# A change to a kernel

A Trainium2 kernel in raw Bass for eight cores. Each change is traced through the code before it is run; then its result is given, and at the end why.

## The inputs

From the reference program:

~~~python
kernel_name = 'mk_prb_d1_jaxref_1024_55f674'
~~~

The reference program's inputs, by name, type and shape, before any split over the cores:

~~~text
L0_attn_inputs: float32 [4, 8192, 1024]
L0_attn_W1: float32 [1024, 2048]
L0_attn_b1: float32 [2048]
L0_attn_W2: float32 [1024, 1024]
L0_attn_b2: float32 [1024]
L0_attn_conv_shared_weight: float32 [16, 15]
L0_ffn_w1: float32 [4096, 1024]
L0_ffn_conv_w: float32 [4096, 1, 3]
L0_ffn_conv_b: float32 [4096]
L0_ffn_w2: float32 [1024, 4096]
~~~

## The kernel

This version passes the check below.

~~~python
import numpy as np
import ml_dtypes
from contextlib import ExitStack
import concourse.bass as bass
import concourse.mybir as mybir
from concourse.bass_utils import run_bass_kernel_spmd
F32 = mybir.dt.float32
BF16 = mybir.dt.bfloat16
FP8 = mybir.dt.float8e4
I32 = mybir.dt.int32
Alu = mybir.AluOpType
Act = mybir.ActivationFunctionType
AX = mybir.AxisListType
D = 1024
E2 = 2048
HID = 4096
KC = 8
NH = 16
NK = 15
CORE_T = 4096
PADL = 128
HALO = 128
IN_T = PADL + CORE_T + HALO
NT = 33
NO = 32
NX = 4
TW = 142
MAGIC = 12582912.0
RSQ = 1597463007.0
WIN = 256
NW = 16
HC = 32
STEPS = NW * HC
FW = 8 + WIN + 8
LAG = 14
C_MX, C_S2 = 6, 8
RND0 = 12
NU = 64
SLOTS = 4
MU_STEP = 5
QU_STEP = 4
QU_FROM = 15
def bg_units(p):
    if 0 <= p and p * MU_STEP < NU:
        return [("mu", u) for u in range(p * MU_STEP, min(NU, (p + 1) * MU_STEP))]
    if p >= QU_FROM and (p - QU_FROM) * QU_STEP < NU:
        i = (p - QU_FROM) * QU_STEP
        return [("qu", u) for u in range(i, min(NU, i + QU_STEP))]
    return []
def build_nc():
    nc = bass.Bass("TRN2", target_bir_lowering=False)
    ap = lambda name, shape, dt, kind: nc.dram_tensor(name, shape, dt, kind=kind).ap()
    x_h = ap("xin", [IN_T, D], F32, "ExternalInput")
    W1_h = ap("W1", [D, E2], F32, "ExternalInput")
    b1_h = ap("b1r", [128, 512], F32, "ExternalInput")
    W2_h = ap("W2", [D, D], F32, "ExternalInput")
    b2b_h = ap("b2b", [128, D], F32, "ExternalInput")
    csw_h = ap("cswr", [128, NH * NK], F32, "ExternalInput")
    w1T_h = ap("fw1t", [D, HID], F32, "ExternalInput")
    cw_h = ap("fcw", [128, HC * 3], F32, "ExternalInput")
    cb_h = ap("fcb", [128, HC], F32, "ExternalInput")
    w2T_h = ap("fw2t", [HID, D], F32, "ExternalInput")
    idb_h = ap("identb", [128, 128], BF16, "ExternalInput")
    out_h = ap("out", [CORE_T, D], F32, "ExternalOutput")
    scr_n = ap("scr_n", [NT + 1, 128, D], BF16, "Internal")
    scr_r = ap("scr_r", [CORE_T, D], F32, "Internal")
    scr_T = ap("scr_T", [NH, 143 * 128], BF16, "Internal")
    ctx = ExitStack()
    ps = lambda name, shape, dt: ctx.enter_context(nc.psum_tensor(name, shape, dt))
    sem = lambda name: ctx.enter_context(nc.semaphore(name))
    sbk = lambda c, name, shape, dt=F32: c.enter_context(nc.sbuf_tensor(name, shape, dt))
    sb = lambda name, shape, dt=F32: sbk(ctx, name, shape, dt)
    q1 = sb("q1", [128, KC * HID], FP8)
    q2 = sb("q2", [128, HC * D], FP8)
    idb = sb("idb", [128, 128], BF16)
    idf = sb("idf", [128, 128])
    cwc = sb("cw_c", [128, HC * 3])
    cbc = sb("cb_c", [128, HC])
    qsum = sb("qsum", [128, 2 * 64])
    qsc = sb("qsc", [128, 8])
    rsp = sb("rsp", [128, 6], BF16)
    rspt = sb("rspt", [128, 4])
    onesb = sb("onesb", [128, 128], BF16)
    nTw = sb("nTw", [128, 2 * KC * FW], BF16)
    ca = ExitStack()
    sa = lambda name, shape, dt=F32: sbk(ca, name, shape, dt)
    W1s = sa("W1s", [128, KC * E2], BF16)
    xn = sa("xn", [128, D])
    xnT = sa("xnT", [128, 2 * D], BF16)
    xnb = sa("xnb", [128, D], BF16)
    nbf = sa("nbf", [128, D], BF16)
    nT = sa("nT", [128, 2 * D], BF16)
    sg = sa("sg", [128, 2 * 512])
    stg = sa("stg", [128, SLOTS * D])
    W2s = sa("W2s", [128, KC * D], BF16)
    convT = sa("convT", [128, KC * WIN], BF16)
    xglu = sa("xglu", [128, 5 * D], BF16)
    Tz = sa("Tz", [128, NH * TW], BF16)
    b2b = sa("b2b_c", [128, D])
    xr = sa("xr", [128, NX * D])
    rt = sa("rt", [128, 2 * D])
    brow = sa("brow", [128, 512], BF16)
    bsel = sa("bsel", [128, 4 * 128], BF16)
    lnc = sa("lnc", [128, 2 * 24])
    ca.close()
    cf = ExitStack()
    sf = lambda name, shape, dt=F32: sbk(cf, name, shape, dt)
    tapA = sf("tapA", [128, 3 * WIN])
    y4 = sf("y4", [128, 2 * 4 * WIN])
    ab4 = sf("ab4", [128, 2 * 4 * WIN])
    mx = sf("mx", [128, 4 * WIN])
    mf = sf("mf", [128, WIN])
    srow = sf("srow", [128, WIN])
    s2b = sf("s2b", [128, 2 * WIN])
    fcol = sf("fcol", [128, 16])
    h2a = sf("h2a", [128, HC * WIN])
    h2b = sf("h2b", [128, HC * WIN])
    n2T = sf("n2T", [128, 2 * HC * 128], BF16)
    qt = sf("qt", [128, 2 * D])
    ro = sf("ro", [128, 2 * D])
    cf.close()
    h2 = [h2a, h2b]
    bk = [ps(f"bk{i}", [128, 512], F32) for i in range(6)]
    bT = ps("bT", [128, 1024], BF16)
    bC = ps("bC", [128, 512], F32)
    bTf = bT[:].bitcast(F32)
    q1f = q1[:].bitcast(F32)
    q2f = q2[:].bitcast(F32)
    land = [q1f[:, i * D:(i + 1) * D] for i in range(8)] + [q2f[:, i * D:(i + 1) * D] for i in range(8)]
    fex = rt[:, 0:240]
    fmx = rt[:, 240:256]
    bcol = rt[:, 256:260]
    b1f = rt[:, D:D + 512]
    b1m = rt[:, D + 512:2 * D]
    zero = convT[:, 0:1144]
    f15 = convT[:, 1144:1144 + NH * NK]
    f1bank = [bk[0], bk[1], bk[2]]
    f2bank = [(bk[3], bk[4]), (bk[5], bTf)]
    d_c = sem("d_const")
    d_cw = sem("d_cw_consts")
    d_z = sem("d_zeros")
    d_t1 = sem("d_filter_stored")
    d_t2 = sem("d_toeplitz")
    d_w1 = [[sem(f"d_W1_{s}_{i}") for i in range(KC)] for s in range(2)]
    d_w2 = [sem(f"d_W2_{i}") for i in range(KC)]
    d_x = [sem(f"d_x{i}") for i in range(NX)]
    d_r = [sem("d_r0"), sem("d_r1")]
    d_n = [sem("d_n0"), sem("d_n1")]
    d_bg = [sem(f"d_stage{i}") for i in range(SLOTS)]
    d_nw = [sem("d_win0"), sem("d_win1")]
    d_rl = [sem("d_resid0"), sem("d_resid1")]
    d_xa = [sem("d_x_added0"), sem("d_x_added1")]
    d_o = [sem("d_out0"), sem("d_out1")]
    p_set = sem("p_memsets")
    p_rs = sem("p_rstd")
    p_ch = sem("p_chain")
    p_q = sem("p_h_scaled")
    a_exp = sem("a_exp")
    a_w1 = sem("a_W1_cast")
    a_w2 = sem("a_W2_cast")
    a_xb = sem("a_xn_bf16")
    a_xT = sem("a_xnT")
    a_sg = [sem("a_gate0"), sem("a_gate1")]
    a_cT = sem("a_convT")
    a_abs = sem("a_abs_sum")
    a_t = sem("a_w_scaled")
    a_q = sem("a_w_ternary")
    a_A = sem("a_tap_mid")
    a_h = sem("a_silu")
    a_ab = sem("a_abs_h")
    a_s2 = sem("a_s2b")
    v_ch = sem("v_chain")
    v_fs = sem("v_filter_shifted")
    v_f = sem("v_filter")
    v_br = sem("v_bias_rows")
    v_w1 = sem("v_W1_cast")
    v_bn = sem("v_stats")
    v_xn = sem("v_xn")
    v_n = sem("v_n_bf16")
    v_nT = sem("v_nT")
    v_gl = [sem("v_glu0"), sem("v_glu1")]
    v_r = sem("v_attn")
    v_cl = sem("v_w_clipped")
    v_sp = sem("v_scale_split")
    v_qs = sem("v_scales")
    v_B = sem("v_tap_left")
    v_Y = sem("v_taps")
    v_m = sem("v_running_max")
    v_fo = sem("v_max_folded")
    v_sr = sem("v_scale_rows")
    v_q = sem("v_h_rounded")
    v_o = sem("v_out")
    t_x = sem("t_xnT")
    t_n = sem("t_nT")
    t_w = [sem("t_W1_set0"), sem("t_W1_set1")]
    t_cv = sem("t_conv")
    t_o = sem("t_W2")
    t_sc = sem("t_scale_sum")
    t_f1 = sem("t_ffn1")
    t_mx = sem("t_maxT")
    t_s2 = sem("t_scaleT")
    t_f2 = sem("t_ffn2")
    xs = lambda p: xr[:, (p % NX) * D:(p % NX + 1) * D]
    xv = lambda t: t.rearrange("p (k c) -> p k c", k=KC)
    def conv_use(p, u):
        return 4 * ((p - 3) // 2) + u + 1
    def is_conv(p):
        return p % 2 == 1 and 3 <= p <= 33
    def is_w2(p):
        return p % 2 == 0 and 4 <= p <= 34
    def sp_n(e, p):
        e.wait_ge(v_nT, p + 1)
        e.dma_start(out=scr_n[p + 1], in_=nT[:, (p % 2) * D:(p % 2 + 1) * D]).then_inc(d_n[p % 2], 16)
    def sp_r(e, t):
        e.wait_ge(v_r, 2 * t + 2)
        e.dma_start(out=scr_r[t * 128:(t + 1) * 128, :], in_=rt[:, (t % 2) * D:(t % 2 + 1) * D]).then_inc(d_r[t % 2], 16)
    def sp_x(e, p):
        if p >= NX:
            e.wait_ge(v_xn, p - NX + 1)
        e.dma_start(out=xs(p), in_=x_h[PADL + 128 * p:PADL + 128 * (p + 1), :]).then_inc(d_x[p % NX], 16)
    def w1_load(e, s, kc):
        e.dma_start(out=land[s * KC + kc].rearrange("p (h c) -> p h c", h=2),
                    in_=W1_h[kc * 128:(kc + 1) * 128, :].rearrange("p (h c) -> p h c", h=2)[:, :, s * 512:(s + 1) * 512]
                    ).then_inc(d_w1[s][kc], 16)
    def sp_win(e, w):
        if w >= 2:
            e.wait_ge(t_f1, HC * (w - 1))
        nw = nTw[:, (w % 2) * KC * FW:(w % 2 + 1) * KC * FW].rearrange("p (k c) -> p k c", k=KC)
        for i in range(2):
            e.dma_start(out=nw[:, :, 8 + 128 * i:136 + 128 * i], in_=xv(scr_n[2 * w + 1 + i])).then_inc(d_nw[w % 2], 16)
        e.dma_start(out=nw[:, :, 0:8], in_=xv(scr_n[2 * w])[:, :, 120:128]).then_inc(d_nw[w % 2], 16)
        e.dma_start(out=nw[:, :, 264:272], in_=xv(scr_n[2 * w + 3])[:, :, 0:8]).then_inc(d_nw[w % 2], 16)
    def sp_resid(e, t):
        if t >= 2:
            e.wait_ge(d_o[t % 2], 16 * (t // 2))
        o = (t % 2) * D
        e.dma_start(out=ro[:, o:o + D], in_=scr_r[t * 128:(t + 1) * 128, :]).then_inc(d_rl[t % 2], 16)
    def sp_out(e, t):
        e.wait_ge(v_o, 2 * t + 2)
        e.dma_start(out=out_h[t * 128:(t + 1) * 128, :], in_=ro[:, (t % 2) * D:(t % 2 + 1) * D]).then_inc(d_o[t % 2], 16)
    def sp(e):
        sp_x(e, 0)
        for kc in range(0, KC, 2):
            w1_load(e, 0, kc)
        sp_x(e, 1)
        for kc in range(0, KC, 2):
            w1_load(e, 1, kc)
        sp_x(e, 2)
        e.wait_ge(p_set, 2)
        flat = scr_T.rearrange("h c -> (h c)").rearrange("(p c) -> p c", p=128)
        e.dma_start(out=flat[:, 0:1144], in_=zero).then_inc(d_z, 16)
        e.dma_start(out=flat[:, 1144:2288], in_=zero).then_inc(d_z, 16)
        e.dma_start(out=scr_n[0], in_=zero[:, 0:D]).then_inc(d_z, 16)
        sp_x(e, 3)
        for kc in range(KC):
            if kc % 2 == 0:
                e.wait_ge(v_w1, kc // 2 + 1)
            else:
                e.wait_ge(a_w1, kc // 2 + 1)
            e.dma_start(out=land[kc], in_=W2_h[kc * 128:(kc + 1) * 128, :]).then_inc(d_w2[kc], 16)
        e.wait_ge(d_z, 48)
        e.wait_ge(v_f, 1)
        e.dma_start(out=scr_T.rearrange("h (t c) -> t h c", c=143)[:, :, 0:NK],
                    in_=f15.rearrange("p (h c) -> p h c", h=NH)).then_inc(d_t1, 16)
        sp_n(e, 0)
        for p in range(0, 33):
            if p == 1:
                e.wait_ge(d_t1, 16)
                e.dma_start(out=Tz[:].rearrange("p (h c) -> p h c", h=NH),
                            in_=scr_T[:, 0:TW * 128].rearrange("h (t c) -> t h c", c=TW)).then_inc(d_t2, 16)
            if is_w2(p - 1):
                sp_r(e, p - 4)
            if p + 4 < NT:
                sp_x(e, p + 4)
            if p + 1 < NT:
                sp_n(e, p + 1)
            if is_w2(p):
                sp_r(e, p - 4)
        e.wait_ge(d_n[0], 16 * 17)
        e.wait_ge(d_n[1], 16 * 16)
        sp_win(e, 0)
        sp_win(e, 1)
        sp_r(e, 29)
        sp_r(e, 30)
        sp_r(e, 31)
        e.wait_ge(d_r[0], 16 * 16)
        e.wait_ge(d_r[1], 16 * 16)
        sp_resid(e, 0)
        sp_resid(e, 1)
        for t in range(NO):
            if t % 2 == 0 and t // 2 + 2 < NW:
                sp_win(e, t // 2 + 2)
            sp_out(e, t)
            if t + 2 < NO:
                sp_resid(e, t + 2)
        e.wait_ge(d_o[0], 16 * 16)
        e.wait_ge(d_o[1], 16 * 16)
    def pool_rstd(e, p):
        c = (p % 2) * 24
        v, y, t = lnc[:, c + 14:c + 15], lnc[:, c + 15:c + 16], lnc[:, c + 16:c + 17]
        yi = y.bitcast(I32)
        e.wait_ge(v_bn, p + 1)
        base = 10 * p
        e.tensor_scalar(yi, v.bitcast(I32), -0.5, RSQ, Alu.mult, Alu.add).then_inc(p_ch, 1)
        for it in range(3):
            e.wait_ge(p_ch, base + 3 * it + 1)
            e.tensor_scalar(t, y, y, v, Alu.mult, Alu.mult).then_inc(p_ch, 1)
            e.wait_ge(p_ch, base + 3 * it + 2)
            e.tensor_scalar(t, t, -0.5, 1.5, Alu.mult, Alu.add).then_inc(p_ch, 1)
            e.wait_ge(p_ch, base + 3 * it + 3)
            e.tensor_tensor(y, y, t, Alu.mult).then_inc(p_ch, 1)
        e.wait_ge(p_ch, base + 10)
        e.nop().then_inc(p_rs, 1)
    def pool_xr(e, t):
        e.wait_ge(d_rl[t % 2], 16 * (t // 2 + 1))
        o = (t % 2) * D
        e.dma_start(out=ro[:, o:o + D], in_=x_h[PADL + t * 128:PADL + (t + 1) * 128, :],
                    accum_op=Alu.add).then_inc(d_xa[t % 2], 16)
    def pool(e):
        e.dma_start(out=fex, in_=csw_h[:]).then_inc(d_c, 16)
        e.dma_start(out=idb[:], in_=idb_h[:]).then_inc(d_c, 16)
        e.dma_start(out=b1f, in_=b1_h[:]).then_inc(d_c, 16)
        e.memset(onesb[:], 1.0).then_inc(p_set, 1)
        e.memset(zero, 0.0).then_inc(p_set, 1)
        pool_rstd(e, 0)
        pool_rstd(e, 1)
        e.dma_start(out=b2b[:], in_=b2b_h[:]).then_inc(d_cw, 16)
        e.dma_start(out=cwc[:], in_=cw_h[:]).then_inc(d_cw, 16)
        e.dma_start(out=cbc[:], in_=cb_h[:]).then_inc(d_cw, 16)
        for p in range(2, NT):
            pool_rstd(e, p)
        e.wait_ge(v_r, 64)
        e.wait_ge(d_r[0], 16 * 16)
        e.wait_ge(d_r[1], 16 * 16)
        for w in range(NW):
            e.wait_ge(a_s2, w + 1)
            for c in range(8):
                ch8 = 8 * w + c
                t, hq = c // 4, c % 4
                if ch8 >= 2:
                    e.wait_ge(v_q, ch8 - 1)
                hin = h2[w % 2][:, hq * 8 * WIN:(hq + 1) * 8 * WIN].rearrange("p (h c) -> p h c", h=8)
                sv = s2b[:, (w % 2) * WIN + t * 128:(w % 2) * WIN + (t + 1) * 128]
                e.tensor_tensor(qt[:, (ch8 % 2) * D:(ch8 % 2 + 1) * D].rearrange("p (h c) -> p h c", h=8),
                                hin[:, :, t * 128:(t + 1) * 128], sv[:, None, :].to_broadcast([128, 8, 128]),
                                Alu.mult).then_inc(p_q, 1)
                if hq == 2:
                    pool_xr(e, 2 * w + t)
    def pe_tx(e, p):
        e.wait_ge(a_xb, p + 1)
        if p:
            e.wait_ge(v_nT, p)
        for kc in range(KC):
            i = e.transpose(bT[:, kc * 128:(kc + 1) * 128], xnb[:, kc * 128:(kc + 1) * 128], idb[:])
        i.then_inc(t_x, 1)
    def pe_tn(e, p):
        e.wait_ge(v_n, p + 1)
        e.wait_ge(a_xT, p + 1)
        for kc in range(KC):
            i = e.transpose(bT[:, kc * 128:(kc + 1) * 128], nbf[:, kc * 128:(kc + 1) * 128], idb[:])
        i.then_inc(t_n, 1)
    def w1_cast_wait(e, s, kc):
        if kc % 2 == 0:
            e.wait_ge(v_w1, 4 * s + kc // 2 + 1)
        else:
            e.wait_ge(a_w1, 4 * s + kc // 2 + 1)
    def pe_w1(e, p, s, ks):
        g, a = bk[2 * s], bk[2 * s + 1]
        xT = xnT[:, (p % 2) * D:(p % 2 + 1) * D]
        for kc in ks:
            if kc == 0:
                e.wait_ge(a_xT, p + 1)
                if p:
                    e.wait_ge(v_gl[s], p)
            if p == 0 and s == 0:
                w1_cast_wait(e, 0, kc)
            if p == 0 and s == 1:
                w1_cast_wait(e, 1, kc)
            lhs = xT[:, kc * 128:(kc + 1) * 128]
            w = W1s[:, kc * E2:(kc + 1) * E2]
            e.matmul(g[:, 0:512], lhs, w[:, D + 512 * s:D + 512 * s + 512], start=(kc == 0), stop=False)
            e.matmul(a[:, 0:512], lhs, w[:, 512 * s:512 * s + 512], start=(kc == 0), stop=False)
        if ks[-1] == KC - 1:
            if p == 0 and s == 0:
                e.wait_ge(v_br, 1)
            e.matmul(g[:, 0:512], bsel[:, (2 + s) * 128:(3 + s) * 128], brow[:], start=False, stop=True)
            e.matmul(a[:, 0:512], bsel[:, s * 128:(s + 1) * 128], brow[:], start=False, stop=True).then_inc(t_w[s], 1)
    def pe_conv(e, p, u):
        G = (p - 3) // 2
        n = conv_use(p, u)
        if n > 1:
            e.wait_ge(a_cT, n - 1)
        e.wait_ge(v_gl[u // 2], min(2 * G + 3, NT))
        if n == 1:
            e.wait_ge(d_t2, 16)
        for cc in range(2):
            for hp in range(2):
                h = 4 * u + 2 * cc + hp
                for j, (tau, lo, hi, o) in enumerate(((2 * G, 7, 142, 0), (2 * G + 1, 0, 135, 121),
                                                      (2 * G + 2, 0, 7, 249), (2 * G - 1, 135, 142, 0))):
                    if tau < 0:
                        continue
                    i = e.matmul(bC[hp * 64:(hp + 1) * 64, cc * 256 + o:cc * 256 + o + hi - lo],
                                 xglu[:, (tau % 5) * D + h * 64:(tau % 5) * D + (h + 1) * 64],
                                 Tz[:, h * TW + lo:h * TW + hi],
                                 start=(cc == 0 and j == 0), stop=True, skip_group_check=True)
        i.then_inc(t_cv, 1)
    def pe_w2(e, t):
        G = t // 2
        e.wait_ge(a_cT, 4 * G + 4)
        if t:
            e.wait_ge(v_r, 2 * t)
        for j in range(KC):
            if t == 0:
                e.wait_ge(a_w2, j + 1)
            lhs = convT[:, j * WIN + (t % 2) * 128:j * WIN + (t % 2 + 1) * 128]
            e.matmul(bk[4][:, 0:512], lhs, W2s[:, j * D:j * D + 512], start=(j == 0), stop=(j == KC - 1))
            i = e.matmul(bk[5][:, 0:512], lhs, W2s[:, j * D + 512:(j + 1) * D], start=(j == 0), stop=(j == KC - 1))
        i.then_inc(t_o, 1)
    def pe_f1(e, k):
        w, hc = k // HC, k % HC
        bank = f1bank[k % 3]
        if hc == 0:
            e.wait_ge(d_nw[w % 2], 64 * (w // 2 + 1))
        if k == 0:
            e.wait_ge(a_q, NU)
            e.wait_ge(v_gl[0], NT)
            e.wait_ge(a_sg[1], NT)
        if k >= 3:
            e.wait_ge(v_Y, k - 2)
        for kc in range(KC):
            o = ((w % 2) * KC + kc) * FW + 7
            i = e.matmul(bank[:, 0:258], q1[:, kc * HID + hc * 128:kc * HID + (hc + 1) * 128],
                         nTw[:, o:o + 258], start=(kc == 0), stop=(kc == KC - 1))
        i.then_inc(t_f1, 1)
    def pe_f2(e, v):
        t, u = v // 16, v % 16
        s = t % 2
        b0, b1 = f2bank[s]
        if u == 0 and t >= 2:
            e.wait_ge(v_o, 2 * (t - 1))
        if v == 0:
            e.wait_ge(v_gl[1], NT)
            e.wait_ge(v_r, 64)
        if u % 4 == 0:
            e.wait_ge(v_q, 4 * t + u // 4 + 1)
        for hc in (2 * u, 2 * u + 1):
            lhs = n2T[:, (s * HC + hc) * 128:(s * HC + hc + 1) * 128]
            e.matmul(b0[:, 0:512], lhs, q2[:, hc * D:hc * D + 512],
                     start=(hc == 0), stop=(hc == HC - 1))
            i = e.matmul(b1[:, 0:512], lhs, q2[:, hc * D + 512:(hc + 1) * D],
                         start=(hc == 0), stop=(hc == HC - 1))
        i.then_inc(t_f2, 1)
    def pe(e):
        e.wait_ge(d_c, 48)
        pe_tx(e, 0)
        pe_tn(e, 0)
        for p in range(0, NT):
            nx = p + 1 < NT
            if nx:
                pe_tx(e, p + 1)
            if is_conv(p):
                pe_conv(e, p, 0)
            if p == 14:
                e.wait_ge(v_sp, 1)
                e.wait_ge(a_cT, 24)
                for k3 in range(3):
                    i = e.matmul(bC[:, 0:2], onesb[:], rsp[:, 2 * k3:2 * k3 + 2], start=(k3 == 0), stop=(k3 == 2))
                i.then_inc(t_sc, 1)
            pe_w1(e, p, 0, range(0, KC))
            if nx:
                pe_tn(e, p + 1)
            if is_conv(p):
                pe_conv(e, p, 1)
            if is_w2(p):
                pe_w2(e, p - 4)
            pe_w1(e, p, 1, range(0, 4))
            if is_conv(p):
                pe_conv(e, p, 2)
            pe_w1(e, p, 1, range(4, KC))
            if is_conv(p):
                pe_conv(e, p, 3)
            if is_w2(p):
                pe_w2(e, p - 3)
        for u in range(4):
            pe_conv(e, 33, u)
            pe_f1(e, u)
        pe_w2(e, 30)
        pe_f1(e, 4)
        pe_f1(e, 5)
        pe_w2(e, 31)
        for k in range(STEPS + HC + LAG):
            w, j = k // HC - 1, k % HC
            if 0 <= w < NW and j == C_MX:
                e.wait_ge(v_fo, w + 1)
                if w:
                    e.wait_ge(a_s2, w)
                for t in range(2):
                    i = e.transpose(bC[:, t * 128:(t + 1) * 128], mf[:, t * 128:(t + 1) * 128], idf[:])
                i.then_inc(t_mx, 1)
            if 0 <= w < NW and j == C_S2:
                e.wait_ge(v_sr, w + 1)
                for t in range(2):
                    i = e.transpose(bC[:, 256 + t * 128:256 + (t + 1) * 128], srow[:, t * 128:(t + 1) * 128], idf[:])
                i.then_inc(t_s2, 1)
            if 6 <= k < STEPS:
                pe_f1(e, k)
            v = k - HC - LAG
            if v >= 0:
                pe_f2(e, v)
    def bg_load(e, n):
        u = n % NU
        dst = stg[:, (n % SLOTS) * D:(n % SLOTS + 1) * D]
        if u < 32:
            src = w1T_h[(u // 4) * 128:(u // 4 + 1) * 128, (u % 4) * D:(u % 4 + 1) * D]
        else:
            src = w2T_h[(u - 32) * 128:(u - 31) * 128, :]
        e.dma_start(out=dst, in_=src).then_inc(d_bg[n % SLOTS], 16)
    def act_bg(e, kind, u):
        n = u if kind == "mu" else NU + u
        buf = stg[:, (n % SLOTS) * D:(n % SLOTS + 1) * D]
        e.wait_ge(d_bg[n % SLOTS], 16 * (n // SLOTS + 1))
        if kind == "mu":
            e.activation(buf, buf, Act.Abs, accum_out=qsum[:, u:u + 1]).then_inc(a_abs, 1)
            if u >= 1 and n - 1 + SLOTS < 2 * NU:
                e.wait_ge(a_abs, u)
                bg_load(e, n - 1 + SLOTS)
        else:
            if u == 0:
                e.wait_ge(v_qs, 1)
                e.wait_ge(a_abs, NU)
                bg_load(e, n - 1 + SLOTS)
            e.activation(buf, buf, Act.Copy, bias=MAGIC, scale=qsc[:, 2 + u // 32:3 + u // 32]).then_inc(a_t, 1)
            if u:
                act_bg_fin(e, u - 1)
    def act_bg_fin(e, u):
        n = NU + u
        buf = stg[:, (n % SLOTS) * D:(n % SLOTS + 1) * D]
        e.wait_ge(v_cl, u + 1)
        if u < 32:
            dst = q1[:, (u // 4) * HID + (u % 4) * D:(u // 4) * HID + (u % 4 + 1) * D]
        else:
            dst = q2[:, (u - 32) * D:(u - 31) * D]
        e.activation(dst, buf, Act.Copy, bias=-MAGIC, saturate=False).then_inc(a_q, 1)
        if u >= 1 and n - 1 + SLOTS < 2 * NU:
            e.wait_ge(a_q, u)
            bg_load(e, n - 1 + SLOTS)
    def act_xb(e, p):
        e.wait_ge(v_xn, p + 1)
        if p:
            e.wait_ge(t_x, p)
        e.activation(xnb[:], xn[:], Act.Copy).then_inc(a_xb, 1)
    def act_xT(e, p):
        e.wait_ge(t_x, p + 1)
        if p >= 2:
            e.wait_ge(t_w[1], p - 1)
        e.activation(xnT[:, (p % 2) * D:(p % 2 + 1) * D], bT[:], Act.Copy).then_inc(a_xT, 1)
    def act_sig(e, p, s):
        e.wait_ge(t_w[s], p + 1)
        if p:
            e.wait_ge(v_gl[s], p)
        e.activation(sg[:, s * 512:(s + 1) * 512], bk[2 * s][:, 0:512], Act.Sigmoid).then_inc(a_sg[s], 1)
    def act_cv(e, p, u):
        n = conv_use(p, u)
        e.wait_ge(t_cv, n)
        if u == 0 and n > 1:
            e.wait_ge(t_o, 2 * ((p - 3) // 2))
        if n == 1:
            e.wait_ge(d_t1, 16)
        e.activation(convT[:, 2 * u * WIN:(2 * u + 2) * WIN], bC[:, 0:512], Act.Copy).then_inc(a_cT, 1)
    def act_A(e, k):
        hc = k % HC
        bank = f1bank[k % 3]
        e.wait_ge(t_f1, k + 1)
        if k >= 3:
            e.wait_ge(v_Y, k - 2)
        e.activation(tapA[:, (k % 3) * WIN:(k % 3 + 1) * WIN], bank[:, 1:1 + WIN], Act.Identity,
                     bias=cbc[:, hc:hc + 1], scale=cwc[:, hc * 3 + 1:hc * 3 + 2]).then_inc(a_A, 1)
    def act_silu(e, Q):
        w, q = Q // 8, Q % 8
        e.wait_ge(v_Y, 4 * Q + 4)
        if w >= 2 and q == 0:
            e.wait_ge(p_q, 8 * (w - 1))
        if Q == 8:
            e.wait_ge(d_r[0], 16 * 16)
            e.wait_ge(d_r[1], 16 * 16)
        e.activation(h2[w % 2][:, q * 1024:(q + 1) * 1024], y4[:, (Q % 2) * 1024:(Q % 2 + 1) * 1024],
                     Act.Silu).then_inc(a_h, 1)
    def act_abs(e, Q):
        w, q = Q // 8, Q % 8
        e.wait_ge(a_h, Q + 1)
        if Q >= 2:
            e.wait_ge(v_m, 7 * ((Q - 2) // 8) + max((Q - 2) % 8, 1))
        e.activation(ab4[:, (Q % 2) * 1024:(Q % 2 + 1) * 1024], h2[w % 2][:, q * 1024:(q + 1) * 1024],
                     Act.Abs).then_inc(a_ab, 1)
    def act_w1(e, s):
        for kc in range(1, KC, 2):
            e.wait_ge(d_w1[s][kc], 16)
            e.activation(W1s[:, kc * E2:(kc + 1) * E2].rearrange("p (h c) -> p h c", h=2)[:, :, s * 512:(s + 1) * 512],
                         land[s * KC + kc].rearrange("p (h c) -> p h c", h=2), Act.Copy).then_inc(a_w1, 1)
    def act(e):
        for s in range(2):
            for kc in range(1, KC, 2):
                w1_load(e, s, kc)
        e.wait_ge(v_fs, 1)
        e.activation(fex, fex, Act.Exp).then_inc(a_exp, 1)
        act_xb(e, 0)
        act_xT(e, 0)
        act_xb(e, 1)
        act_w1(e, 0)
        for n in range(SLOTS):
            bg_load(e, n)
        act_w1(e, 1)
        for p in range(0, 34):
            units = bg_units(p)
            if 1 <= p <= NT:
                act_sig(e, p - 1, 1)
            if is_conv(p - 1):
                act_cv(e, p - 1, 3)
            if p + 1 < NT:
                act_xT(e, p + 1)
            if is_conv(p) and p < NT:
                act_cv(e, p, 0)
            for kind, u in units[0:2]:
                act_bg(e, kind, u)
            if p + 2 < NT:
                act_xb(e, p + 2)
            if p < NT:
                act_sig(e, p, 0)
            if is_conv(p) and p < NT:
                act_cv(e, p, 1)
            for kind, u in units[2:]:
                act_bg(e, kind, u)
            if is_conv(p) and p < NT:
                act_cv(e, p, 2)
            if units and units[-1] == ("qu", NU - 1):
                act_bg_fin(e, NU - 1)
            if p == 1:
                for kc in range(KC):
                    e.wait_ge(d_w2[kc], 16)
                    e.activation(W2s[:, kc * D:(kc + 1) * D], land[kc], Act.Copy).then_inc(a_w2, 1)
        e.wait_ge(t_w[1], NT)
        e.wait_ge(v_gl[1], NT)
        e.wait_ge(d_n[0], 16 * 17)
        e.wait_ge(d_n[1], 16 * 16)
        for u in range(4):
            act_cv(e, 33, u)
            act_A(e, u)
        for k in range(STEPS + HC + LAG):
            w, j = k // HC - 1, k % HC
            if 4 <= k < STEPS:
                act_A(e, k)
            if k >= 4 and k % 4 == 0 and k // 4 - 1 < STEPS // 4:
                act_silu(e, k // 4 - 1)
            if k >= 4 and k % 4 == 1 and k // 4 - 1 < STEPS // 4:
                act_abs(e, k // 4 - 1)
            if 0 <= w < NW and j == C_S2:
                e.wait_ge(t_s2, w + 1)
                if w >= 2:
                    e.wait_ge(p_q, 8 * (w - 1))
                e.activation(s2b[:, (w % 2) * WIN:(w % 2 + 1) * WIN], bC[:, 256:512], Act.Copy).then_inc(a_s2, 1)
    chain = [0]
    def ch(i):
        chain[0] += 1
        i.then_inc(v_ch, 1)
    def cw(e):
        e.wait_ge(v_ch, chain[0])
    def dve_filter_shift(e):
        f3 = fex.rearrange("p (a b) -> p a b", b=NK)
        m3 = fmx.rearrange("p (a b) -> p a b", b=1)
        e.wait_ge(d_c, 48)
        ch(e.reduce_max(m3, f3, AX.X))
        cw(e)
        e.tensor_sub(f3, f3, m3.to_broadcast([128, NH, NK])).then_inc(v_fs, 1)
    def dve_filter(e):
        f3 = fex.rearrange("p (a b) -> p a b", b=NK)
        m3 = fmx.rearrange("p (a b) -> p a b", b=1)
        e.wait_ge(a_exp, 1)
        ch(e.reduce_sum(m3, f3, AX.X))
        cw(e)
        ch(e.reciprocal(fmx, fmx))
        cw(e)
        e.tensor_mul(f15.rearrange("p (a b) -> p a b", b=NK), f3, m3.to_broadcast([128, NH, NK])).then_inc(v_f, 1)
    def dve_bias_rows(e):
        ch(e.memset(brow[:], 0.0))
        cw(e)
        ch(e.tensor_copy(brow[0:32, :], b1f[0:32, :]))
        hib = xnT[:, D:D + 512]
        ch(e.tensor_copy(hib, b1f))
        cw(e)
        ch(e.tensor_copy(b1m, hib))
        cw(e)
        ch(e.tensor_sub(b1f, b1f, b1m))
        cw(e)
        ch(e.tensor_copy(brow[32:64, :], b1f[32:64, :]))
        ch(e.tensor_copy(hib, b1f))
        cw(e)
        ch(e.tensor_copy(b1m, hib))
        cw(e)
        ch(e.tensor_sub(b1f, b1f, b1m))
        cw(e)
        ch(e.tensor_copy(brow[64:96, :], b1f[64:96, :]))
        ch(e.tensor_copy(idf[:], idb[:]))
        cw(e)
        e.wait_ge(p_set, 1)
        ch(e.tensor_add(bcol, idf[:, 0:4], idf[:, 32:36]))
        cw(e)
        ch(e.tensor_add(bcol, bcol, idf[:, 64:68]))
        cw(e)
        for q in range(4):
            i = e.tensor_scalar_mul(bsel[:, q * 128:(q + 1) * 128], onesb[:], bcol[:, q:q + 1])
            if q < 3:
                ch(i)
        cw(e)
        i.then_inc(v_br, 1)
    def dve_w1(e, s):
        for kc in range(0, KC, 2):
            e.wait_ge(d_w1[s][kc], 16)
            e.tensor_copy(W1s[:, kc * E2:(kc + 1) * E2].rearrange("p (h c) -> p h c", h=2)[:, :, s * 512:(s + 1) * 512],
                          land[s * KC + kc].rearrange("p (h c) -> p h c", h=2)).then_inc(v_w1, 1)
    def ln_a(e, p):
        c = (p % 2) * 24
        e.wait_ge(d_x[p % NX], 16 * (p // NX + 1))
        ch(e.bn_stats(lnc[:, c:c + 6], xs(p)[:, 0:512]))
        ch(e.bn_stats(lnc[:, c + 6:c + 12], xs(p)[:, 512:1024]))
        cw(e)
        ch(e.bn_aggr(lnc[:, c + 12:c + 14], lnc[:, c:c + 12]))
        cw(e)
        e.tensor_scalar_add(lnc[:, c + 14:c + 15], lnc[:, c + 13:c + 14], 1e-5).then_inc(v_bn, 1)
    def ln_b(e, p):
        c = (p % 2) * 24
        e.wait_ge(p_rs, p + 1)
        if p:
            e.wait_ge(v_n, p)
        e.tensor_scalar(xn[:], xs(p), lnc[:, c + 12:c + 13], lnc[:, c + 15:c + 16],
                        Alu.subtract, Alu.mult).then_inc(v_xn, 1)
        e.wait_ge(v_xn, p + 1)
        ch(e.reduce_max(lnc[:, c + 17:c + 18], xn[:], AX.X, apply_absolute_value=True))
        cw(e)
        ch(e.tensor_scalar(lnc[:, c + 18:c + 19], lnc[:, c + 17:c + 18], 1e-5, 1.0 / 127.0, Alu.max, Alu.mult))
        cw(e)
        ch(e.reciprocal(lnc[:, c + 19:c + 20], lnc[:, c + 18:c + 19]))
        cw(e)
    def ln_c(e, p):
        c = (p % 2) * 24
        e.wait_ge(a_xb, p + 1)
        ch(e.tensor_scalar(xn[:], xn[:], lnc[:, c + 19:c + 20], MAGIC, Alu.mult, Alu.add))
        cw(e)
        if p:
            e.wait_ge(t_n, p)
        e.tensor_scalar(nbf[:], xn[:], MAGIC, lnc[:, c + 18:c + 19], Alu.subtract, Alu.mult).then_inc(v_n, 1)
    def dve_nT(e, p):
        e.wait_ge(t_n, p + 1)
        if p >= 2:
            e.wait_ge(d_n[p % 2], 16 * (p // 2))
        e.tensor_copy(nT[:, (p % 2) * D:(p % 2 + 1) * D], bT[:]).then_inc(v_nT, 1)
    def dve_glu(e, p, s):
        e.wait_ge(a_sg[s], p + 1)
        n = p - 5
        if n >= 0:
            G = (n - 1) // 2 + 1 if n % 2 else n // 2
            e.wait_ge(t_cv, min(4 * G + 2 * s + 2, 64))
        e.tensor_tensor(xglu[:, (p % 5) * D + 512 * s:(p % 5) * D + 512 * s + 512],
                        bk[2 * s + 1][:, 0:512], sg[:, s * 512:(s + 1) * 512], Alu.mult).then_inc(v_gl[s], 1)
    def dve_r(e, t):
        e.wait_ge(t_o, t + 1)
        if t == 0:
            e.wait_ge(d_cw, 48)
            e.wait_ge(v_br, 1)
            e.wait_ge(v_f, 1)
        if t >= 2:
            e.wait_ge(d_r[t % 2], 16 * (t // 2))
        r = rt[:, (t % 2) * D:(t % 2 + 1) * D]
        e.tensor_add(r[:, 0:512], bk[4][:, 0:512], b2b[:, 0:512]).then_inc(v_r, 1)
        e.tensor_add(r[:, 512:1024], bk[5][:, 0:512], b2b[:, 512:1024]).then_inc(v_r, 1)
    def dve_clip(e, kind, u):
        if kind == "mu":
            return
        n = NU + u
        buf = stg[:, (n % SLOTS) * D:(n % SLOTS + 1) * D]
        e.wait_ge(a_t, u + 1)
        e.tensor_scalar(buf, buf, MAGIC + 1.0, MAGIC - 1.0, Alu.min, Alu.max).then_inc(v_cl, 1)
    def dve_scales_split(e):
        e.wait_ge(a_abs, NU)
        S = qsc[:, 0:2]
        ch(e.reduce_sum(S.rearrange("p (a b) -> p a b", b=1),
                        qsum[:, 0:64].rearrange("p (a b) -> p a b", b=32), AX.X))
        cw(e)
        ch(e.tensor_copy(rsp[:, 0:2], S))
        cw(e)
        ch(e.tensor_copy(rspt[:, 0:2], rsp[:, 0:2]))
        cw(e)
        ch(e.tensor_sub(rspt[:, 2:4], S, rspt[:, 0:2]))
        cw(e)
        ch(e.tensor_copy(rsp[:, 2:4], rspt[:, 2:4]))
        cw(e)
        ch(e.tensor_copy(rspt[:, 0:2], rsp[:, 2:4]))
        cw(e)
        ch(e.tensor_sub(rspt[:, 2:4], rspt[:, 2:4], rspt[:, 0:2]))
        cw(e)
        e.tensor_copy(rsp[:, 4:6], rspt[:, 2:4]).then_inc(v_sp, 1)
    def dve_scales(e):
        e.wait_ge(t_sc, 1)
        ch(e.tensor_scalar(qsc[:, 0:2], bC[:, 0:2], 1.0 / (HID * D), 1e-5, Alu.mult, Alu.max))
        cw(e)
        ch(e.reciprocal(qsc[:, 2:4], qsc[:, 0:2]))
        e.wait_ge(d_cw, 48)
        ch(e.tensor_scalar_mul(cwc[:], cwc[:], qsc[:, 0:1]))
        cw(e)
        e.nop().then_inc(v_qs, 1)
    def dve_taps(e, k):
        hc = k % HC
        bank = f1bank[k % 3]
        A = tapA[:, (k % 3) * WIN:(k % 3 + 1) * WIN]
        Y = y4[:, (k % 8) * WIN:(k % 8 + 1) * WIN]
        e.wait_ge(a_A, k + 1)
        e.scalar_tensor_tensor(A, bank[:, 0:WIN], cwc[:, hc * 3:hc * 3 + 1], A, Alu.mult, Alu.add).then_inc(v_B, 1)
        e.wait_ge(v_B, k + 1)
        if k >= 8 and k % 4 == 0:
            e.wait_ge(a_h, k // 4 - 1)
        e.scalar_tensor_tensor(Y, bank[:, 2:2 + WIN], cwc[:, hc * 3 + 2:hc * 3 + 3], A,
                               Alu.mult, Alu.add).then_inc(v_Y, 1)
    def dve_max(e, Q):
        w, q = Q // 8, Q % 8
        if q == 0:
            return
        e.wait_ge(a_ab, Q + 1)
        b0, b1 = ab4[:, 0:1024], ab4[:, 1024:2048]
        if q == 1:
            if w:
                e.wait_ge(v_fo, w)
            e.tensor_max(mx[:], b0, b1).then_inc(v_m, 1)
        else:
            e.wait_ge(v_m, 7 * w + q - 1)
            e.tensor_max(mx[:], mx[:], b1 if q % 2 else b0).then_inc(v_m, 1)
        if q == 7:
            e.wait_ge(v_m, 7 * w + 7)
            ch(e.tensor_max(mx[:, 0:512], mx[:, 0:512], mx[:, 512:1024]))
            cw(e)
            if w:
                e.wait_ge(t_mx, w)
            e.tensor_max(mf[:], mx[:, 0:256], mx[:, 256:512]).then_inc(v_fo, 1)
    def dve_s2(e, w):
        e.wait_ge(t_mx, w + 1)
        o = (w % 2) * 8
        am, c2, s2, ec = (fcol[:, o + 2 * i:o + 2 * i + 2] for i in range(4))
        ch(e.reduce_max(am.rearrange("p (a b) -> p a b", b=1),
                        bC[:, 0:256].rearrange("p (a b) -> p a b", b=128), AX.X))
        cw(e)
        ch(e.tensor_scalar(c2, am, 1e-5, 1.0 / 127.0, Alu.max, Alu.mult))
        cw(e)
        ch(e.reciprocal(s2, c2))
        cw(e)
        if w:
            e.wait_ge(t_s2, w)
        e.tensor_copy(srow[:].rearrange("p (a b) -> p a b", b=128),
                      s2.rearrange("p (a b) -> p a b", b=1).to_broadcast([128, 2, 128])).then_inc(v_sr, 1)
        if w >= 2:
            e.wait_ge(v_o, 4 * (w - 1))
        ch(e.tensor_scalar_mul(ec, c2, qsc[:, 1:2]))
    def dve_round(e, c8):
        t, hq = c8 // 4, c8 % 4
        e.wait_ge(p_q, c8 + 1)
        if t >= 2:
            e.wait_ge(t_f2, 16 * (t - 2) + 4 * (hq + 1))
        o = ((t % 2) * HC + 8 * hq) * 128
        e.tensor_scalar(n2T[:, o:o + 1024], qt[:, (c8 % 2) * D:(c8 % 2 + 1) * D], MAGIC, MAGIC,
                        Alu.add, Alu.subtract).then_inc(v_q, 1)
    def dve_out(e, t):
        w = t // 2
        e.wait_ge(t_f2, 16 * (t + 1))
        e.wait_ge(d_xa[t % 2], 16 * (t // 2 + 1))
        if t % 2 == 0:
            cw(e)
        ec = fcol[:, (w % 2) * 8 + 6 + t % 2:(w % 2) * 8 + 7 + t % 2]
        r = ro[:, (t % 2) * D:(t % 2 + 1) * D]
        b = f2bank[t % 2]
        for i in range(2):
            rr = r[:, i * 512:(i + 1) * 512]
            e.scalar_tensor_tensor(rr, b[i][:, 0:512], ec, rr, Alu.mult, Alu.add).then_inc(v_o, 1)
    def dve(e):
        ln_a(e, 0)
        dve_filter_shift(e)
        ln_b(e, 0)
        ln_c(e, 0)
        dve_bias_rows(e)
        ln_a(e, 1)
        dve_nT(e, 0)
        dve_w1(e, 0)
        ln_b(e, 1)
        ln_c(e, 1)
        dve_w1(e, 1)
        dve_filter(e)
        ln_a(e, 2)
        for p in range(0, NT + 1):
            units = bg_units(p)
            if p >= 1:
                dve_glu(e, p - 1, 1)
            if p == 13:
                dve_scales_split(e)
            if p == 14:
                dve_scales(e)
            if is_w2(p - 1):
                dve_r(e, p - 4)
            for kind, u in units[0:1]:
                dve_clip(e, kind, u)
            if p + 2 < NT:
                ln_b(e, p + 2)
            for kind, u in units[1:2]:
                dve_clip(e, kind, u)
            if p < NT:
                dve_glu(e, p, 0)
            if p + 1 < NT:
                dve_nT(e, p + 1)
            for kind, u in units[2:3]:
                dve_clip(e, kind, u)
            if is_w2(p):
                dve_r(e, p - 4)
            if p + 2 < NT:
                ln_c(e, p + 2)
            for kind, u in units[3:]:
                dve_clip(e, kind, u)
            if p + 3 < NT:
                ln_a(e, p + 3)
        for k in range(STEPS + HC + LAG + 4):
            if k < STEPS:
                dve_taps(e, k)
            if k == 4:
                dve_r(e, 30)
            if k == 6:
                dve_r(e, 31)
            if k >= 6 and (k - 6) % 4 == 0 and (k - 6) // 4 < STEPS // 4:
                dve_max(e, (k - 6) // 4)
            w, j = k // HC - 1, k % HC
            if 0 <= w < NW and j == C_MX - 1:
                dve_s2(e, w)
            c8 = k - HC - RND0
            if c8 >= 0 and c8 % 4 == 0 and c8 // 4 < 8 * NW:
                dve_round(e, c8 // 4)
            t = k - HC - LAG - 17
            if t >= 0 and t % 16 == 0 and t // 16 < NO:
                dve_out(e, t // 16)
    with nc.Block() as block:
        @block.sync
        def _(e):
            sp(e)
        @block.vector
        def _(e):
            dve(e)
        @block.scalar
        def _(e):
            act(e)
        @block.gpsimd
        def _(e):
            pool(e)
        @block.tensor
        def _(e):
            pe(e)
    ctx.close()
    return nc
def prep_inputs(L0_attn_inputs, L0_attn_W1, L0_attn_b1, L0_attn_W2, L0_attn_b2,
                L0_attn_conv_shared_weight, L0_ffn_w1, L0_ffn_conv_w, L0_ffn_conv_b,
                L0_ffn_w2):
    x = np.asarray(L0_attn_inputs, dtype=np.float32)
    W1 = np.ascontiguousarray(np.asarray(L0_attn_W1, np.float32))
    b1 = np.asarray(L0_attn_b1, np.float32)
    W2 = np.ascontiguousarray(np.asarray(L0_attn_W2, np.float32))
    b2 = np.asarray(L0_attn_b2, np.float32)
    csw = np.asarray(L0_attn_conv_shared_weight, np.float32)
    fw1 = np.ascontiguousarray(np.asarray(L0_ffn_w1, np.float32))
    fcw = np.asarray(L0_ffn_conv_w, np.float32)
    fcb = np.asarray(L0_ffn_conv_b, np.float32)
    fw2 = np.ascontiguousarray(np.asarray(L0_ffn_w2, np.float32))
    b1r = np.zeros((128, 512), np.float32)
    for i in range(3):
        b1r[32 * i:32 * i + 4] = b1.reshape(4, 512)
    b2b = np.ascontiguousarray(np.broadcast_to(b2[None, :], (128, D)))
    ident = np.eye(128, dtype=np.float32).astype(ml_dtypes.bfloat16)
    def csw_rep(flip):
        c = csw if flip else csw[:, ::-1]
        return np.ascontiguousarray(np.broadcast_to(c.reshape(1, NH * NK), (128, NH * NK)))
    def cw_rep(flip):
        c = fcw[:, 0, ::-1] if flip else fcw[:, 0, :]
        return np.ascontiguousarray(c.reshape(HC, 128, 3).transpose(1, 0, 2).reshape(128, HC * 3))
    cb_rs = np.ascontiguousarray(fcb.reshape(HC, 128).T)
    fw1t = np.ascontiguousarray(fw1.T)
    fw2t = np.ascontiguousarray(fw2.T)
    in_maps = []
    for c in range(8):
        b, h = c // 2, c % 2
        xb = x[b]
        if h == 1:
            xb = xb[::-1]
        xpad = np.zeros((IN_T, D), np.float32)
        xpad[PADL:PADL + CORE_T] = xb[0:CORE_T]
        xpad[PADL + CORE_T:] = xb[CORE_T:CORE_T + HALO]
        in_maps.append({
            "xin": np.ascontiguousarray(xpad),
            "W1": W1, "b1r": b1r, "W2": W2, "b2b": b2b,
            "cswr": csw_rep(h == 1),
            "fw1t": fw1t, "fcw": cw_rep(h == 1), "fcb": cb_rs, "fw2t": fw2t,
            "identb": ident,
        })
    return in_maps
def kernel(L0_attn_inputs, L0_attn_W1, L0_attn_b1, L0_attn_W2, L0_attn_b2,
           L0_attn_conv_shared_weight, L0_ffn_w1, L0_ffn_conv_w, L0_ffn_conv_b,
           L0_ffn_w2):
    in_maps = prep_inputs(L0_attn_inputs, L0_attn_W1, L0_attn_b1, L0_attn_W2,
                          L0_attn_b2, L0_attn_conv_shared_weight, L0_ffn_w1,
                          L0_ffn_conv_w, L0_ffn_conv_b, L0_ffn_w2)
    nc = build_nc()
    res = run_bass_kernel_spmd(nc, in_maps, core_ids=list(range(8)))
    x = np.asarray(L0_attn_inputs)
    B, S, _ = x.shape
    out = np.empty((B, S, D), np.float32)
    for c in range(8):
        b, h = c // 2, c % 2
        oc = np.asarray(res.results[c]["out"])
        if h == 0:
            out[b, 0:CORE_T] = oc
        else:
            out[b, CORE_T:] = oc[::-1]
    return out
~~~

## The check

Each version is built for the chip and then run in the instruction-level simulator with its race detector on. The run must end, and the outputs must be finite and agree with the reference within bounds. A version can fail by a data race, a semaphore race, a deadlock, NaN or inf, wrong values, a read of memory that it has not written, or a refusal by the build. The simulator fills memory that was never written with NaN and refuses most reads of bytes that still belong to an earlier tile. The race detector takes semaphore waits and drains, with what follows from them, as order. Queue order serves between TensorE's matmuls and transposes, except in the row-tile case below; on another engine it does not order a compute instruction's write after an earlier compute instruction's read, whatever the distance. It also counts as data races, when nothing orders them, two engines on one PSUM bank and 32-partition quadrant, reads included; two matmuls from different row tiles of one tiling mode into one bank and quadrant; and two Pool instructions in which different Q7 cores both read or both write the same 16 partitions, the cores being counted from each operand's start partition. A wait on an engine's compute instruction covers its earlier compute instructions. Most reads of SBUF or PSUM bytes last written under another tensor's name are refused, padding included.

## Change 1, to the kernel above

~~~diff
--- before.py
+++ after.py
@@ -33,13 +33,17 @@
 STEPS = NW * HC
 FW = 8 + WIN + 8
 LAG = 14
-C_MX, C_S2 = 6, 8
-RND0 = 12
+C_MX, C_S2 = 5, 7
+RND0 = 11
 NU = 64
 SLOTS = 4
 MU_STEP = 5
 QU_STEP = 4
 QU_FROM = 15
+def on_pool(k):
+    return k % 2 == 1
+def n_pool(k):
+    return k // 2
 def bg_units(p):
     if 0 <= p and p * MU_STEP < NU:
         return [("mu", u) for u in range(p * MU_STEP, min(NU, (p + 1) * MU_STEP))]
@@ -106,6 +110,8 @@
     cf = ExitStack()
     sf = lambda name, shape, dt=F32: sbk(cf, name, shape, dt)
     tapA = sf("tapA", [128, 3 * WIN])
+    tapB = sf("tapB", [128, 2 * WIN])
+    tapC = sf("tapC", [128, 2 * WIN])
     y4 = sf("y4", [128, 2 * 4 * WIN])
     ab4 = sf("ab4", [128, 2 * 4 * WIN])
     mx = sf("mx", [128, 4 * WIN])
@@ -155,6 +161,7 @@
     p_rs = sem("p_rstd")
     p_ch = sem("p_chain")
     p_q = sem("p_h_scaled")
+    p_Y = sem("p_taps_added")
     a_exp = sem("a_exp")
     a_w1 = sem("a_W1_cast")
     a_w2 = sem("a_W2_cast")
@@ -166,6 +173,7 @@
     a_t = sem("a_w_scaled")
     a_q = sem("a_w_ternary")
     a_A = sem("a_tap_mid")
+    a_C = sem("a_tap_right")
     a_h = sem("a_silu")
     a_ab = sem("a_abs_h")
     a_s2 = sem("a_s2b")
@@ -316,6 +324,33 @@
         o = (t % 2) * D
         e.dma_start(out=ro[:, o:o + D], in_=x_h[PADL + t * 128:PADL + (t + 1) * 128, :],
                     accum_op=Alu.add).then_inc(d_xa[t % 2], 16)
+    def pool_tap(e, k):
+        n = n_pool(k)
+        e.wait_ge(v_B, k + 1)
+        e.wait_ge(a_C, n + 1)
+        if k >= 8:
+            e.wait_ge(a_h, k // 4 - 1)
+        o = (n % 2) * WIN
+        e.tensor_tensor(y4[:, (k % 8) * WIN:(k % 8 + 1) * WIN], tapB[:, o:o + WIN], tapC[:, o:o + WIN],
+                        Alu.add).then_inc(p_Y, 1)
+    def pool_q(e, ch8):
+        w, c = ch8 // 8, ch8 % 8
+        t, hq = c // 4, c % 4
+        if c == 0:
+            e.wait_ge(a_s2, w + 1)
+        if ch8 == 0:
+            e.wait_ge(v_r, 64)
+            e.wait_ge(d_r[0], 16 * 16)
+            e.wait_ge(d_r[1], 16 * 16)
+        if ch8 >= 2:
+            e.wait_ge(v_q, ch8 - 1)
+        hin = h2[w % 2][:, hq * 8 * WIN:(hq + 1) * 8 * WIN].rearrange("p (h c) -> p h c", h=8)
+        sv = s2b[:, (w % 2) * WIN + t * 128:(w % 2) * WIN + (t + 1) * 128]
+        e.tensor_tensor(qt[:, (ch8 % 2) * D:(ch8 % 2 + 1) * D].rearrange("p (h c) -> p h c", h=8),
+                        hin[:, :, t * 128:(t + 1) * 128], sv[:, None, :].to_broadcast([128, 8, 128]),
+                        Alu.mult).then_inc(p_q, 1)
+        if hq == 2:
+            pool_xr(e, 2 * w + t)
     def pool(e):
         e.dma_start(out=fex, in_=csw_h[:]).then_inc(d_c, 16)
         e.dma_start(out=idb[:], in_=idb_h[:]).then_inc(d_c, 16)
@@ -329,23 +364,12 @@
         e.dma_start(out=cbc[:], in_=cb_h[:]).then_inc(d_cw, 16)
         for p in range(2, NT):
             pool_rstd(e, p)
-        e.wait_ge(v_r, 64)
-        e.wait_ge(d_r[0], 16 * 16)
-        e.wait_ge(d_r[1], 16 * 16)
-        for w in range(NW):
-            e.wait_ge(a_s2, w + 1)
-            for c in range(8):
-                ch8 = 8 * w + c
-                t, hq = c // 4, c % 4
-                if ch8 >= 2:
-                    e.wait_ge(v_q, ch8 - 1)
-                hin = h2[w % 2][:, hq * 8 * WIN:(hq + 1) * 8 * WIN].rearrange("p (h c) -> p h c", h=8)
-                sv = s2b[:, (w % 2) * WIN + t * 128:(w % 2) * WIN + (t + 1) * 128]
-                e.tensor_tensor(qt[:, (ch8 % 2) * D:(ch8 % 2 + 1) * D].rearrange("p (h c) -> p h c", h=8),
-                                hin[:, :, t * 128:(t + 1) * 128], sv[:, None, :].to_broadcast([128, 8, 128]),
-                                Alu.mult).then_inc(p_q, 1)
-                if hq == 2:
-                    pool_xr(e, 2 * w + t)
+        for k in range(STEPS + HC + LAG):
+            if k < STEPS and on_pool(k):
+                pool_tap(e, k)
+            c8 = k - HC - C_S2
+            if c8 >= 0 and c8 % 4 == 0 and c8 // 4 < 8 * NW:
+                pool_q(e, c8 // 4)
     def pe_tx(e, p):
         e.wait_ge(a_xb, p + 1)
         if p:
@@ -417,6 +441,11 @@
             e.matmul(bk[4][:, 0:512], lhs, W2s[:, j * D:j * D + 512], start=(j == 0), stop=(j == KC - 1))
             i = e.matmul(bk[5][:, 0:512], lhs, W2s[:, j * D + 512:(j + 1) * D], start=(j == 0), stop=(j == KC - 1))
         i.then_inc(t_o, 1)
+    def bank_free(e, k):
+        if on_pool(k):
+            e.wait_ge(v_B, k + 1)
+        else:
+            e.wait_ge(v_Y, k + 1 - n_pool(k + 1))
     def pe_f1(e, k):
         w, hc = k // HC, k % HC
         bank = f1bank[k % 3]
@@ -427,7 +456,7 @@
             e.wait_ge(v_gl[0], NT)
             e.wait_ge(a_sg[1], NT)
         if k >= 3:
-            e.wait_ge(v_Y, k - 2)
+            bank_free(e, k - 3)
         for kc in range(KC):
             o = ((w % 2) * KC + kc) * FW + 7
             i = e.matmul(bank[:, 0:258], q1[:, kc * HID + hc * 128:kc * HID + (hc + 1) * 128],
@@ -573,12 +602,22 @@
         bank = f1bank[k % 3]
         e.wait_ge(t_f1, k + 1)
         if k >= 3:
-            e.wait_ge(v_Y, k - 2)
+            if on_pool(k - 3):
+                e.wait_ge(v_B, k - 2)
+            else:
+                e.wait_ge(v_Y, k - 2 - n_pool(k - 2))
         e.activation(tapA[:, (k % 3) * WIN:(k % 3 + 1) * WIN], bank[:, 1:1 + WIN], Act.Identity,
                      bias=cbc[:, hc:hc + 1], scale=cwc[:, hc * 3 + 1:hc * 3 + 2]).then_inc(a_A, 1)
+        if on_pool(k):
+            n = n_pool(k)
+            if n >= 2:
+                e.wait_ge(p_Y, n - 1)
+            e.activation(tapC[:, (n % 2) * WIN:(n % 2 + 1) * WIN], bank[:, 2:2 + WIN], Act.Copy,
+                         scale=cwc[:, hc * 3 + 2:hc * 3 + 3]).then_inc(a_C, 1)
     def act_silu(e, Q):
         w, q = Q // 8, Q % 8
-        e.wait_ge(v_Y, 4 * Q + 4)
+        e.wait_ge(v_Y, 2 * Q + 2)
+        e.wait_ge(p_Y, 2 * Q + 2)
         if w >= 2 and q == 0:
             e.wait_ge(p_q, 8 * (w - 1))
         if Q == 8:
@@ -813,13 +852,21 @@
         bank = f1bank[k % 3]
         A = tapA[:, (k % 3) * WIN:(k % 3 + 1) * WIN]
         Y = y4[:, (k % 8) * WIN:(k % 8 + 1) * WIN]
+        c0, c2 = cwc[:, hc * 3:hc * 3 + 1], cwc[:, hc * 3 + 2:hc * 3 + 3]
         e.wait_ge(a_A, k + 1)
-        e.scalar_tensor_tensor(A, bank[:, 0:WIN], cwc[:, hc * 3:hc * 3 + 1], A, Alu.mult, Alu.add).then_inc(v_B, 1)
+        if on_pool(k):
+            n = n_pool(k)
+            e.wait_ge(a_C, n + 1)
+            if n >= 2:
+                e.wait_ge(p_Y, n - 1)
+            e.scalar_tensor_tensor(tapB[:, (n % 2) * WIN:(n % 2 + 1) * WIN], bank[:, 0:WIN], c0, A,
+                                   Alu.mult, Alu.add).then_inc(v_B, 1)
+            return
+        e.scalar_tensor_tensor(A, bank[:, 0:WIN], c0, A, Alu.mult, Alu.add).then_inc(v_B, 1)
         e.wait_ge(v_B, k + 1)
         if k >= 8 and k % 4 == 0:
             e.wait_ge(a_h, k // 4 - 1)
-        e.scalar_tensor_tensor(Y, bank[:, 2:2 + WIN], cwc[:, hc * 3 + 2:hc * 3 + 3], A,
-                               Alu.mult, Alu.add).then_inc(v_Y, 1)
+        e.scalar_tensor_tensor(Y, bank[:, 2:2 + WIN], c2, A, Alu.mult, Alu.add).then_inc(v_Y, 1)
     def dve_max(e, Q):
         w, q = Q // 8, Q % 8
         if q == 0:
~~~

### Trace

1. The diff, hunk by hunk.
 - Constants: C_MX 6→5, C_S2 8→7, RND0 12→11. New helpers `on_pool` (odd k) and `n_pool(k)=k//2`.
 - SBUF: `tapB` and `tapC`, 2×256 fp32 each, are placed after `tapA`, so `y4` to `ro` move up.
 - Semaphores: `p_Y` and `a_C`.
 - Pool: `pool_tap` writes y4 for odd k. `pool_q` holds the old scaling body, and the loop now runs over k.
 - PE: `bank_free` replaces the v_Y wait.
 - Act: split wait in `act_A`, a new `tapC` copy, and `act_silu` waits on v_Y and p_Y.
 - DVE: odd k writes tapB and returns.

2. Space and the moved overlaps. tapB and tapC add 4096 bytes. Relative to the shared base, the attention set ends at 135808. The ffn set ended at 126016 and now ends at 130112, so the peak does not grow.
 New positions: tapB 3072–5120, tapC 5120–7168, y4 7168–15360, fcol up to 31808, h2a 31808–64576, h2b 64576–97344, n2T 97344–113728, qt 113728–121920, ro 121920–130112.
 Old tenants: W1s 0–32768, stg 53248–69632, W2s 69632–86016, convT up to 90112, xglu up to 100352, Tz up to 104896, b2b up to 108992, xr up to 125376, rt up to 133568.

3. Does any moved buffer land on a tenant still in use?
 - Taps, y4, mx and s2b lie in W1s. Act runs `e.wait_ge(t_w[1], NT)` before `act_A(0)`; DVE follows a_A and Pool follows v_B, so PE's W1s reads are ordered.
 - h2a covers xn to stg. Act has also waited v_gl[1] and both d_n counts. The stg reads finish before `e.wait_ge(a_q, NU)` in `pe_f1(0)`, upstream of every silu.
 - h2b covers W2s, convT and xglu. `if Q == 8` keeps the d_r waits, which imply v_r 64 and t_o 32.
 - n2T and qt now take more of xr. `pool_q(0)` keeps `e.wait_ge(v_r, 64)`, behind which all DVE reads of xr and b2b stand; a_s2 covers PE's Tz and xglu reads.
 - ro now covers rt slot 0 and 640 bytes of slot 1. SP waits d_r[0] and d_r[1] at 256 before `sp_resid(0)`, so the stores from rt have finished.

4. Removed block. Its waits were v_r 64, d_r twice, a_s2 per window and v_q per chunk. All reappear in `pool_q`; the first three now guard ch8=0 instead of the start. Pool taps running earlier write only y4, in W1s, covered by step 3.

5. Counts. v_B rises for every k. v_Y rises for even k: after k=0 it is 1, after k=2 it is 2, after k=510 it is 256. `k + 1 - n_pool(k + 1)` gives 1, 2, 256. In `act_A`, k=3 waits v_Y 3−2−0=1, and k=4 waits v_B 2. Silu Q=0 wants v_Y 2 and p_Y 2, which are k=0,2 and k=1,3. Q=127 wants 256 of each, which is all of them. Each new semaphore has one incrementing engine.

6. Can PE refill a bank while Act still reads it for tapC? For odd k, PE waits only v_B. DVE raised v_B after `e.wait_ge(a_C, n + 1)`, so Act's read lies before it. The same wait keeps DVE and Act off one bank at once, the collision that the Trainium skill's PSUM page counts even for two reads. For even k, DVE starts after a_A and PE waits v_Y.

7. Reuse of the small buffers. tapB and tapC slot n%2 was last read by tap n−2; both writers wait p_Y n−1, for example n=2 waits 1. tapA at odd k is read only by the v_B instruction, which `act_A(k+3)` awaits. y4 slot k%8: Pool k=9 waits a_h 1, so silu 0 has read its half; k=511 waits a_h 126. DVE waits at k%4==0, and k%4==2 stands behind that.

8. Startup. PE `pe_f1(3)` waits v_Y 1, met by `dve_taps(0)`. Act reaches `act_A(3)` with n=1, so no p_Y wait. `pe_f1(4)` waits v_B 2. `pe_w2(31)` waits v_r 62, raised at DVE k=4, where only `act_A(4)` and t_o are needed. DVE k=5 needs p_Y 1, from Pool k=1. Nothing circles.

9. Steady state: can Pool's scaling block the taps in a cycle? `pool_q(0)` runs at k=39, after tap 39, and waits a_s2 1. Act raises it at k=39 after `act_A(39)`, needing t_s2 from PE k=39 ahead of f1(39). That needs v_sr from DVE k=36, which needs t_mx from PE k=37 ahead of f1(37), which needs v_fo from DVE k=34, after abs 7 at Act k=33. Silu 7 at k=32 needs tap 31. Every dependence goes to an earlier iteration, or to an earlier place in the same one.
 A delayed Pool matters first at DVE k=45 (tap 41), after all of these.

10. Other back-waits. `pool_q(ch8)` at 39+4·ch8 waits for the round at DVE 35+4·ch8. `dve_round(c8)` at 43+4·c8 waits for Pool 39+4·c8. PE's f2 at 46+v waits for DVE three iterations back. `pool_xr(t)` at Pool 47+16t needs `dve_out(t-2)` at DVE 31+16t. `dve_out(t)` at 63+16t needs t_f2 from PE 61+16t. Silu of window w at Act 32w+4 waits for Pool 32w+3, whose tap needs only Act and DVE 32w+3. All point backwards.

11. Earlier C_MX and C_S2. PE still waits `a_s2, w` and `v_sr, w + 1` around bC. DVE's reduce of bC precedes v_sr, so PE's second transpose does not meet it. The ec slot keeps its v_o wait: 15+32w comes before 36+32w.

12. Ends of loops. Pool's last chunk, 127, falls at k=547 of 558. DVE's last round is k=551 and its last out is 559 of 562. PE's last v is 511.

13. Legality and values. Pool's add reads and writes SBUF only, all from partition 0. DVE's new instruction has one PSUM input. `Act.Copy` with a pointer scale is already used for qsc; cwc is ready because Act passed v_qs. The sum keeps its three terms, y = (mid + left) + right; at most a last-bit rounding differs ahead of the int8 rounding. tapB, tapC and y4 are written before they are read.

14. Weighing. No fault is found. The riskiest new access is Act's second read of the bank for tapC, closed by DVE's `e.wait_ge(a_C, n + 1)` ahead of v_B. The next is Pool's double role, whose waits all point backwards. The forecast is a pass, with a small remainder for an overlooked ordering.

Verdict before the run: it passes the check (chance of passing: 88 in 100).

### Result

The version passed the check. It also gave the right result on a Trainium2 chip.

## Why change 1 passed

A near version failed with a data race:

~~~text
PsumBankConflict: PSUM bank conflict (core 0): PE WRITE(bk0) and the earlier DVE READ(bk0) both use PSUM bank 0, partitions 0-31, and nothing orders them: the earlier instruction is DVE instruction #596 and engine PE is only synchronized with DVE instructions through #592.
[cut]
~~~

From that version to this one:

~~~diff
--- before.py
+++ after.py
@@ -44,5 +44,5 @@
     return k % 2 == 1
 def n_pool(k):
-    return (k + 1) // 2
+    return k // 2
 def bg_units(p):
     if 0 <= p and p * MU_STEP < NU:
@@ -339,4 +339,8 @@
         if c == 0:
             e.wait_ge(a_s2, w + 1)
+        if ch8 == 0:
+            e.wait_ge(v_r, 64)
+            e.wait_ge(d_r[0], 16 * 16)
+            e.wait_ge(d_r[1], 16 * 16)
         if ch8 >= 2:
             e.wait_ge(v_q, ch8 - 1)
@@ -361,7 +365,4 @@
         for p in range(2, NT):
             pool_rstd(e, p)
-        e.wait_ge(v_r, 64)
-        e.wait_ge(d_r[0], 16 * 16)
-        e.wait_ge(d_r[1], 16 * 16)
         for k in range(STEPS + HC + LAG):
             if k < STEPS and on_pool(k):
~~~

The place that could break most easily is the refill of a PSUM bank. Only even k raise `v_Y` now, so PE must convert k to a count. `bank_free` does this with `e.wait_ge(v_Y, k + 1 - n_pool(k + 1))`, and `return k // 2` counts the odd k below its argument. For k=0 the target is 1, so `pe_f1(3)` writes bk0 only after DVE's second tap read of it.

With `(k + 1) // 2` the same line gives 0+1−1 = 0, a wait that is met at once. The message names PE WRITE(bk0) against an earlier DVE READ(bk0). The pair is `pe_f1(3)` and the k=0 taps: the tap code is DVE's only reader of bk0, and in that version DVE does not get past k=1, as the next paragraph shows. The rule comes from the message and the Trainium skill's PSUM page: two engines on one bank and quadrant must be ordered.

That helper also numbered tapB and tapC. At k=1 DVE would wait for `a_C` 2, while Act's second copy at k=3 would wait for `p_Y` 1, which needs that DVE step. The printed message reports the race, not this hang.

For odd k, PE waits for `v_B` alone. This suffices because DVE passes `e.wait_ge(a_C, n + 1)` first, so Act's read is over too.

The trace in hindsight. The forecast was right. Step 5 decided it: it worked `k + 1 - n_pool(k + 1)` out to 1, 2, 256, the very count the near version had one too low; step 6 closed the odd banks.

Step 8's "only `act_A(4)` and t_o are needed" is false: `dve_r(30)` also waits for `d_r[0]` 240.

Step 9's "Every dependence goes to an earlier iteration" is false: DVE k=36 waits for `t_mx` from PE k=37. Its "matters first at DVE k=45" is false: `dve_round(0)` at DVE k=43 already waits for `p_q` 1, and silu 10 at Act k=44 for `p_Y` 22, taps 41 and 43.

The clean run settles the doubts about bank order and deadlock in the simulator. No step rested on left-out lines.

To carry over. When a semaphore stops rising on every iteration because some work moves to another engine, put the first index into each count helper and check that the wait's target includes the very read it guards. A target of 0 guards nothing.
